# A change to a kernel

A Trainium2 kernel in raw Bass. Each change is traced through the code before it is run; then its result is given, and at the end why.

## The inputs

The reference program's inputs, by name, type and shape:

~~~text
L0_attn_a_x: float32 [4, 512, 256]
L0_attn_a_log_decay: float32 [16]
L0_attn_a_Wq: float32 [256, 256]
L0_attn_a_Wk: float32 [256, 256]
L0_attn_a_Wv: float32 [256, 256]
L0_attn_a_Wo: float32 [256, 256]
L0_attn_a_Wg1: float32 [256, 16]
L0_attn_a_Wg2: float32 [16, 256]
L0_attn_a_norm_w: float32 [256]
L0_attn_b_Wq: float32 [256, 256]
L0_attn_b_Wk: float32 [256, 64]
L0_attn_b_Wv: float32 [256, 64]
L0_attn_b_Wout: float32 [256, 256]
L0_ffn_gate_weight: float32 [32, 256]
L0_ffn_gate_up_proj: float32 [32, 192, 256]
L0_ffn_down_proj: float32 [32, 256, 96]
~~~

## The kernel

This version passes the check below. Parts that the changes do not touch are left out, as marked.

~~~python
from contextlib import ExitStack, contextmanager
import concourse.bass as bass
import numpy as np
from concourse import mybir
F32 = mybir.dt.float32
F32R = mybir.dt.float32r
I32 = mybir.dt.int32
U32 = mybir.dt.uint32
ALU = mybir.AluOpType
ACT = mybir.ActivationFunctionType
AX = mybir.AxisListType
P = 128
B, N, D = 4, 512, 256
TT = N // P
NT = B * TT
KD = D // P
H, HD = 16, 16
# ... lines 18 to 20 left out
E, TOPK, KEEP = 32, 8, 0.8
RANKS = TOPK - 1
assert (TOPK - 1) / TOPK > KEEP
INTER = 96
QKV = D + 2 * KV * HD
ROW = D + 2 * E
ROOM = NT * P + P
DUMMY = E * ROOM
NOWHERE = 1 << 20
CLASSES = 4
COVERED = [int(n * TT * RANKS) + (E if n < B else 0) for n in (2, 3, 3.5, B)]
# ... lines 32 to 38 stand in the diff
PHASES = ((1, 24), (2, 28), (3, TILES - 52))
WIDE = E * 2 * INTER
AREA = 4 * TT * H * HD + TT * QKV + 3 * 4 * TT * KV * HD
PASSES = (("hi", "hi"), ("hi", "lo"), ("lo", "hi"))
@contextmanager
def signals(nc):
    given = []
    def sem(name):
        given.append(nc.alloc_semaphore(name))
        return given[-1]
    yield sem
    nc.clear_and_free_semaphores(given)
    nc.all_engine_barrier()
class Area:
    def __init__(self, nc, ctx, name, columns):
        ctx.enter_context(nc.sbuf_tensor(name, [P, columns], F32))
        self.nc, self.name, self.end = nc, name, nc.sbuf_base
        self.start = self.end - 4 * columns
class Placer:
    def __init__(self, area, use, at=None):
        self.area, self.use, self.at = area, use, area.start if at is None else at
# ... lines 60 to 65 left out
def loaded_parts(nc, ctx, name, shape):
    hi = ctx.enter_context(nc.sbuf_tensor(f"{name}_hi", shape, F32R))
    area = Area(nc, ctx, f"{name}_area", int(np.prod(shape[1:])))
    return Parts(hi, Placer(area, name).take("lo", shape, F32R)), Placer(area, name).take("raw", shape, F32)
class Steps:
    def __init__(self, eng, sem, base=0):
        self.eng, self.sem, self.base, self.n = eng, sem, base, 0
# ... lines 73 to 75 left out
    def settle(self):
        self.eng.wait_ge(self.sem, self.base + self.n)
class Parts:
    def __init__(self, hi, lo):
        self.hi, self.lo = hi, lo
    def __getitem__(self, i):
        return Parts(self.hi[i], self.lo[i])
def product(nc, out, stationary, moving, start, stop):
    pairs = [(s, m, sp, mp) for s, m in zip(stationary, moving) for sp, mp in PASSES]
    for i, (s, m, sp, mp) in enumerate(pairs):
        last = nc.tensor.matmul(out, s.hi if sp == "hi" else s.lo, m.hi if mp == "hi" else m.lo,
# ... lines 87 to 89 left out
def lightning(nc, X, ident, ps, d, area, routing, xs_dram, tables_loaded, first_loads, x_loaded, load_down):
    HH = H // KD
    QUADS = H // 4
    UNITS = QUADS * TT
    HT2 = TT // 2
    W = HT2 * P
    STEPS_AHEAD = UNITS // 2
    DRAIN = 11
    FINAL = 2 * QUADS + 2
    BY_ACT = 36
    SPREAD = ((0, 1), (2,), (4,), (5,), (6,), (3,), (7,), (8,), (9, 11), (10,), (12,), (13, 14), (15,), (16,))
    SPREAD_LAST = ((0, 1), (2,), (4,), (5,), (6,), (3,), (7,), (8,), (), (9, 11), (10,), (), (12,), (13,))
# ... lines 102 to 104 left out
    with ExitStack() as ctx:
        signal = ctx.enter_context(signals(nc))
        def sb(n, shape, dt=F32):
            return ctx.enter_context(nc.sbuf_tensor(f"a_{n}", shape, dt))
        def sem(n):
            return signal(f"a_{n}")
        def parts(n, shape):
# ... lines 112 to 128 left out
        left = sb("left", [P, 1])
# ... lines 130 to 177 left out
        y_ready, y_added = sem("y_ready"), sem("y_added")
# ... lines 179 to 191 left out
        def first(b):
            return isinstance(b, int) and b == 0
        def last(b):
# ... lines 195 to 198 left out
        def steps_at(unit):
            for f in range(B - 1):
                at, table = unit - (f + 1) * UNITS - FINAL, SPREAD_LAST if f == B - 2 else SPREAD
# ... lines 202 to 217 left out
        def scatters_at(unit):
            for k in range(sent_until(unit), sent_until(unit + 1)):
                yield k // routing.ALL, k % routing.ALL
            at = 2 * (unit - B * UNITS - 2 * QUADS)
# ... lines 222 to 224 left out
        def next_half(u, b):
            nth = u // STEPS_AHEAD + 1
# ... lines 227 to 235 left out
        def split_loaded(eng, loads, loaded):
            eng.wait_ge(loaded, 16 * len(loads))
            for w, raw, _ in loads:
                nc.scalar.copy(w.hi[:, :, :], raw[:, :, :]).then_inc(w_hi_done, 1)
        def split_rest(eng, loads, before):
            for i, (w, raw, _) in enumerate(loads):
                eng.wait_ge(w_hi_done, before + i + 1)
# ... lines 243 to 245 left out
        def _(sp):
# ... lines 247 to 255 left out
            sp.wait_ge(kv_sb, NT)
            load_down(sp)
        @block.tensor
        def _(pe):
# ... lines 260 to 348 left out
            def finish(n, q, b):
                c = TT * b + n
                if q == 1 and exists(c - 3):
# ... lines 352 to 354 left out
                    product(nc, ps[:, bank_y, D:2 * D], [og_t[:, k, :] for k in range(KD)],
                            [w_o[:, k, :] for k in range(KD)], True, True).then_inc(y_ready, 1)
# ... lines 357 to 403 left out
        def _(act):
# ... lines 405 to 433 left out
            def finish(n, q, b):
# ... lines 435 to 445 left out
                if q == 3 and exists(c - 2):
                    act.wait_ge(og_turned, c - 1)
                    if some(c - 2):
                        act.wait_ge(y_ready, c - 2)
# ... lines 450 to 494 left out
        def _(pool):
            def mask(u, b):
# ... lines 497 to 504 left out
                rows = head_rows[:, (q % 2) * 4:(q % 2) * 4 + 4][:, :, None].broadcast_to([P, 4, P])
                nc.gpsimd.tensor_tensor(q_mask[:, q % 2, :, :], src, rows, ALU.mult).then_inc(mask_ready, 1)
# ... lines 507 to 542 left out
        def _(dve):
# ... lines 544 to 593 left out
            def finish(n, q, b):
# ... lines 595 to 599 left out
                if q == 2 and exists(c - 3):
                    dve.wait_ge(y_ready, c - 2)
                    x = X[:, bass.ds(c - 3, 1), :]
                    nc.vector.tensor_tensor(x, x, ps[:, bank_y, D:2 * D][:, None, :], ALU.add).then_inc(y_added, 1)
# ... lines 604 to 612 left out
                if q == 2 and exists(c - 2):
                    rows = og[:, n % 2, :].rearrange("p (h e) -> p h e", e=HD)
# ... lines 615 to 621 left out
                if q == 3 and exists(c - 1):
                    dve.wait_ge(sq_ready, c)
                    nc.vector.tensor_reduce(ss[:, :], sq[:, :].rearrange("p (h e) -> p h e", e=HD),
                                            AX.X, ALU.add).then_inc(ss_ready, 1)
# ... lines 626 to 628 left out
                    nc.vector.tensor_scalar(ms[:, :], ss[:, :], 1.0 / HD, 1e-5, ALU.mult, ALU.add).then_inc(ms_ready, 1)
# ... lines 630 to 676 left out
class Norm:
    def __init__(self, nc, take, signal, name, xn, tiles=TT):
        def sb(n, shape):
            return take(f"{name}_{n}", shape, F32)
        def sem(n):
            return signal(f"{name}_{n}")
        self.nc, self.xn, self.tiles = nc, xn, tiles
        self.steps = 2 * tiles + 1
        self.stats = sb("stats", [P, tiles, 6])
        self.mean_var = sb("mean_var", [P, tiles, 2])
        self.eps = sb("eps", [P, tiles])
        self.var_eps = sb("var_eps", [P, tiles])
        self.root = sb("root", [P, tiles])
        self.rstd = sb("rstd", [P, tiles])
        self.root_ready = sem("root_ready")
        self.var_ready, self.rstd_ready = sem("var_ready"), sem("rstd_ready")
        self.xn_ready, self.turned = sem("xn_ready"), sem("turned")
        self.hi_ready, self.lo_ready = sem("hi_ready"), sem("lo_ready")
    def exponent(self, eng):
        self.nc.gpsimd.memset(self.root[:, :], -0.5).then_inc(self.root_ready, 1)
        eng.wait_ge(self.root_ready, 1)
    def statistics(self, eng, steps, f, x):
# ... lines 699 to 706 left out
        nc.vector.tensor_tensor(self.var_eps[:, :], self.mean_var[:, :, 1], self.eps[:, :],
                                ALU.add).then_inc(self.var_ready, 1)
    def invert(self, eng, f):
        eng.wait_ge(self.var_ready, f + 1)
        self.nc.gpsimd.tensor_tensor(self.rstd[:, :], self.var_eps[:, :], self.root[:, :],
                                     ALU.pow).then_inc(self.rstd_ready, 1)
    def scale(self, eng, f, x):
        if not (isinstance(f, int) and f == 0):
            eng.wait_ge(self.turned, KD * f)
        eng.wait_ge(self.rstd_ready, f + 1)
# ... lines 717 to 719 left out
    def turn(self, eng, f, k, ident, bank):
        eng.wait_ge(self.xn_ready, self.tiles * (f + 1))
# ... lines 722 to 725 left out
    def high(self, eng, f, k, xt, bank):
        eng.wait_ge(self.turned, KD * f + k + 1)
        self.nc.scalar.copy(xt.hi[:, k, :], bank[:, 0:self.tiles * P]).then_inc(self.hi_ready, 1)
    def low(self, eng, f, k, xt, bank):
        eng.wait_ge(self.hi_ready, KD * f + k + 1)
        self.nc.vector.tensor_tensor(xt.lo[:, k, :], bank[:, 0:self.tiles * P], xt.hi[:, k, :].bitcast(F32),
                                     ALU.subtract).then_inc(self.lo_ready, 1)
    def wait_low(self, eng, f, k):
        eng.wait_ge(self.lo_ready, KD * f + k + 1)
class Tables:
    def __init__(self, nc, sb):
        self.upper = sb("upper", [P, P])
        self.ones = sb("ones", [P, P])
        self.w_r = sb("w_r", [P, KD, E])
        self.pad_rows = sb("pad_rows", [P, ROW])
        self.iota = sb("iota", [P, 2])
        self.shift = sb("shift", [P, 2])
        self.dummy = sb("dummy_row", [P, 2])
        self.first = sb("first", [P, E])
        self.expert = sb("expert", [P, CLASSES * E])
        self.first_row = sb("first_row", [P, E])
        self.carry = sb("carry", [P, E])
        self.slot = sb("slot", [P, TT])
class Routing:
# ... lines 750 to 753 left out
    RINGS = 2
    ALL = TT * RANKS
    def __init__(self, nc, take, signal, name, X, ident, tables, rows, xt, tab, pads, index):
        def sb(n, shape, dt=F32):
            return take(f"{name}_{n}", shape, dt)
        def sem(n):
            return signal(f"{name}_{n}")
        self.nc, self.X, self.ident, self.tables = nc, X, ident, tables
        self.rows, self.xt, self.tab, self.pads, self.index = rows, xt, tab, pads, index
# ... lines 763 to 782 left out
        self.kept = sb("kept", [P, TT, RANKS])
# ... lines 784 to 791 left out
        self.before = sb("before", [P, TT + 1, E])
        self.place = self.found
        self.placed8 = self.cum
        self.count = sb("count", [P, 2, E])
# ... lines 796 to 807 left out
        self.nth = self.own[:, 0, 0:TT, :]
# ... lines 809 to 811 left out
        self.row = sb("row", [P, 2])
# ... lines 813 to 820 left out
        self.counted, self.listed, self.padded = sem("counted"), sem("listed"), sem("padded")
# ... lines 822 to 824 left out
        self.most = STORED - 1
    CONSTANTS = 5
    def set_constants(self):
        nc = self.nc
        nc.vector.memset(self.prob[:, :, E:], -1.0).then_inc(self.const_set, 1)
        nc.vector.memset(self.key[:, :, RANKS:], -1.0).then_inc(self.const_set, 1)
# ... lines 831 to 843 left out
    def scatter(self, pool, f, k, xs):
        t, r = k // RANKS, k % RANKS
        if k == 0:
            pool.wait_ge(self.index_ready, f + 1)
        self.nc.gpsimd.indirect_dma_start(
            xs, bass.IndirectOffsetOnAxis(self.index[:, f, t, r:r + 1].bitcast(U32), 0),
            self.x_rows(f)[:, t, :], None, bounds_check=self.most, oob_is_err=True).then_inc(self.scattered[f], 16)
# ... lines 851 to 896 left out
    def vector(self, dve, step, f, banks):
        nc, tables = self.nc, self.tables
# ... lines 899 to 902 left out
        if step == 0:
# ... lines 904 to 909 left out
            nc.vector.tensor_scalar(self.var_eps[:, :], self.mean_var[:, :, 1], 1e-5, None,
                                    ALU.add).then_inc(self.var_ready, 1)
        if step == 2:
# ... lines 913 to 915 left out
            rows = self.x_rows(f)
# ... lines 917 to 938 left out
        if step == 8:
# ... lines 940 to 957 left out
            nc.vector.tensor_reduce(self.total[:, :], self.best[:, :, :], AX.X,
                                    ALU.add).then_inc(self.chosen_ready, 1)
# ... lines 960 to 999 left out
        if step == 12:
# ... lines 1001 to 1011 left out
            nc.vector.tensor_scalar(self.index[:, f, :, :], self.placed8[:, :, 0:RANKS], -1.0, None,
                                    ALU.add).then_inc(self.index_ready, 1)
            if f == B - 1:
                dve.wait_ge(self.counted, f + 1)
                nc.vector.tensor_scalar(self.pads[:, :], self.count[:, 0, :], -1.0, None, ALU.add).then_inc(self.padded, 1)
# ... lines 1017 to 1019 left out
        for n, (after, tiles) in enumerate(PHASES):
# ... lines 1021 to 1031 left out
    def count_tiles(self, dve, f):
        nc, tables = self.nc, self.tables
# ... lines 1034 to 1046 left out
    def list_tiles(self, dve, step, n, tiles):
        nc, tables = self.nc, self.tables
        steps = Steps(dve, self.lst)
        steps.n = self.lst_n
        final = n == len(PHASES) - 1
# ... lines 1052 to 1093 left out
        if step == 16:
# ... lines 1095 to 1116 left out
            nc.vector.tensor_tensor(self.tab[:, n, 2:4], self.row[:, :], tables.dummy[:, :], ALU.add).then_inc(self.listed, 1)
        self.lst_n = steps.n
    def wait_tiles(self, eng, n):
        eng.wait_ge(self.listed, n + 1)
class Results:
    RING = 2
    FOLDS = RANKS.bit_length()
    def __init__(self, nc, sem, X, ys, slots, parts, y_dram):
        self.nc, self.X, self.ys, self.slots, self.parts, self.y_dram = nc, X, ys, slots, parts, y_dram
        self.scattered = [sem(f"scattered{i}") for i in range(RESULTS)]
        self.loaded = [sem(f"loaded{i}") for i in range(self.RING)]
        self.folded, self.added = sem("folded"), sem("added")
        self.most = NT * P * RANKS - 1
    def at(self, u):
        return (u - TILES // 2) % RESULTS
    def wait_free(self, eng, u):
        if u >= RESULTS:
            eng.wait_ge(self.scattered[self.at(u)], 32 * (u // RESULTS))
    def wait_scattered(self, eng, pairs):
        for u in range(max(0, pairs - RESULTS), pairs):
            eng.wait_ge(self.scattered[self.at(u)], 32 * (u // RESULTS + 1))
    def scatter(self, pool, u):
        i = self.at(u)
        for j in range(2):
            self.nc.gpsimd.indirect_dma_start(
                self.y_dram, bass.IndirectOffsetOnAxis(self.slots[:, i, j:j + 1].bitcast(U32), 0), self.ys[:, i, j, :],
                None, bounds_check=self.most, oob_is_err=False).then_inc(self.scattered[i], 16)
    def load(self, sp, t):
        if t >= self.RING:
            sp.wait_ge(self.added, t - self.RING + 1)
        rows = self.y_dram[t * P * RANKS:(t + 1) * P * RANKS, :].rearrange("(p r) n -> p r n", r=RANKS)
        sp.dma_start(self.parts[:, t % self.RING, :, :], rows).then_inc(self.loaded[t % self.RING], 16)
    def add(self, dve, t):
        dve.wait_ge(self.loaded[t % self.RING], 16 * (t // self.RING + 1))
        parts, left = self.parts[:, t % self.RING, :, :], RANKS
        for fold in range(self.FOLDS):
            pairs, left = left // 2, (left + 1) // 2
            self.nc.vector.tensor_tensor(parts[:, 0:pairs, :], parts[:, 0:pairs, :], parts[:, left:left + pairs, :],
# ... lines 1155 to 1162 stand in the diff
    GU = 2 * INTER
    FLUSH = 4
# ... lines 1165 to 1170 stand in the diff
        signal = ctx.enter_context(signals(nc))
        def sb(n, shape, dt=F32):
            return ctx.enter_context(nc.sbuf_tensor(f"{name}_{n}", shape, dt))
        def sem(n):
            return signal(f"{name}_{n}")
        xs = sb("xs", [P, RING, 2, ROW])
# ... lines 1177 to 1180 left out
        loaded = [sem(f"loaded{i}") for i in range(RING)]
        turned, xt_sb, gu_ready, silu_done = sem("turned"), sem("xt_sb"), sem("gu_ready"), sem("silu_done")
        h_zero, h_ready, h_turned, ht_sb = sem("h_zero"), sem("h_ready"), sem("h_turned"), sem("ht_sb")
        down_ready, y_ready, pads_stored = sem("down_ready"), sem("y_ready"), sem("pads_stored")
# ... lines 1185 to 1193 left out
        def from_list(eng, engine, u, first, most):
            n, at = place(u)
            if at == 0:
                routing.wait_tiles(eng, n)
            return nc.values_load_multi_w_load_instructions(
                routing.tab[at:at + 1, n, first:first + 2], engines=[engine], min_val=0, max_val=most,
                skip_runtime_bounds_check_because="the list is clipped to the experts and their rows")[1]
        def experts_of(eng, engine, u):
            return from_list(eng, engine, u, 0, E - 1)
        def rows_of(sp, u):
            return from_list(sp, mybir.EngineType.SP, u, 2, STORED - P)
        @block.sync
        def _(sp):
            def load(u):
                n, at = place(u)
# ... lines 1209 to 1219 stand in the diff
                    sp.wait_ge(routing.padded, 1)
                rows = nc.values_load_multi_w_load_instructions(
                    routing.pads[0:1, first:first + count], engines=[mybir.EngineType.SP], min_val=0,
                    max_val=DUMMY - P, skip_runtime_bounds_check_because="an expert has at most every token")[1]
                for row in rows:
                    sp.dma_start(xs_dram[bass.ds(row, P), :],
                                 routing.tables.pad_rows[:, :]).then_inc(pads_stored, 16)
            def load_results(t):
                if t == 0 or LOADED[t] > LOADED[t - 1]:
                    results.wait_scattered(sp, LOADED[t])
                results.load(sp, t)
                if out_rows is not None and t >= results.RING:
                    store(t - results.RING)
# ... lines 1233 to 1247 stand in the diff
                sp.wait_ge(out_stored, 16 * NT)
        @block.tensor
        def _(pe):
            def turn(u):
                pe.wait_ge(loaded[u % RING], 32 * (u // RING + 1))
                if u >= 2:
                    pe.wait_ge(xt_sb, u - 1)
                for j in range(2):
                    for k in range(KD):
                        o = (KD * j + k) * P
                        ins = nc.tensor.transpose(ps[:, bank_x[u % 2], o:o + P], xs[:, u % RING, j, k * P:(k + 1) * P],
                                                  ident[:, :])
                ins.then_inc(turned, 1)
            def gate_up(u):
                experts = experts_of(pe, mybir.EngineType.PE, u)
# ... lines 1263 to 1280 left out
            def down(u, experts):
                pe.wait_ge(ht_sb, u + 1)
                if u >= 2:
                    pe.wait_ge(y_ready, u - 1)
# ... lines 1285 to 1304 left out
        def _(act):
# ... lines 1306 to 1319 left out
                    act.wait_ge(down_ready, u - 1)
                nc.scalar.copy(hts[:, u % 2, :], ps[:, bank_h, 0:2 * P]).then_inc(ht_sb, 1)
            def keep_result(u):
                act.wait_ge(down_ready, u + 1)
                results.wait_free(act, u)
                nc.scalar.copy(results.ys[:, results.at(u), :, :],
                               ps[:, bank_y[u % 2], :].rearrange("p (j n) -> p j n", j=2)).then_inc(y_ready, 1)
            for step, f in steps_at(0):
                routing.scalar(act, step, f, bank_route)
            for u in range(PAIRS + FLUSH):
                if u < PAIRS:
                    keep_x(u)
                if 0 <= u - 1 < PAIRS:
                    silu(u - 1)
                if 0 <= u - 4 < PAIRS:
                    keep_result(u - 4)
                if 0 <= u - 2 < PAIRS:
                    keep_hidden(u - 2)
                for step, f in steps_at(u) if u > 0 else ():
                    routing.scalar(act, step, f, bank_route)
        @block.vector
        def _(dve):
# ... lines 1342 to 1351 stand in the diff
                else:
                    dve.wait_ge(h_zero, 1)
                for j in range(2):
                    share = xs[:, u % RING, j, bass.ds(experts[j] + D, 1)]
# ... lines 1356 to 1360 left out
            for u in range(PAIRS + 6 * TT):
                if 0 <= u - 1 < PAIRS:
                    gated(u - 1)
                for step, f in steps_at(u):
                    routing.vector(dve, step, f, bank_route)
                for t in adds_at(u):
                    results.add(dve, t)
# ... lines 1368 to 1374 stand in the diff
                for f, k in scatters_at(u):
                    routing.scatter(pool, f, k, xs_dram)
# ... lines 1377 to 1384 stand in the diff
    GROUP = TT * 2
    UNITS = KV * GROUP
    ROT = D + KV * HD
    HEADS = H + KV
    STEPS = UNITS // 2
    RING = 4
# ... lines 1391 to 1393 left out
    with ExitStack() as ctx:
        signal = ctx.enter_context(signals(nc))
        def sb(n, shape, dt=F32):
            return ctx.enter_context(nc.sbuf_tensor(f"b_{n}", shape, dt))
        def sem(n):
            return signal(f"b_{n}")
# ... lines 1400 to 1413 left out
        root = sb("root", [P, 2, TT])
        warm = sb("warm", [P, 1])
        xn = work[:, 0:TT * D].rearrange("p (t n) -> p t n", t=TT)
# ... lines 1417 to 1423 stand in the diff
        heads = sb("heads", [P, TT, D])
        in_turn = Placer(turned_area, "b_turned")
        heads_t = Parts(in_turn.take("hi", [P, KD, 2 * P], F32R), in_turn.take("lo", [P, KD, 2 * P], F32R))
        assert nc.sbuf_base <= PARTS_AT
# ... lines 1428 to 1441 left out
        y_ready, y_added = sem("y_ready"), sem("y_added")
        w_loaded, w_hi_done, w_lo_done = sem("w_loaded"), sem("w_hi_done"), sem("w_lo_done")
        VEC = norm.steps + 6 * TT
        FINISH = 10
        bank_values, bank_out = 6, 7
# ... lines 1447 to 1453 stand in the diff
                  (sin[:, :, :].rearrange("p t n -> p (t n)"), d["sin"])]
        raw_q = raw[:, :, 0:D]
        raw_k = raw[:, :, D:ROT]
# ... lines 1457 to 1460 left out
        def first(b):
            return isinstance(b, int) and b == 0
        def last(b):
            return isinstance(b, int) and b == B - 1
        def x_of(f):
            return X[:, bass.ds(f * TT, TT), :]
        def turn_bank(f, i):
            return 0 if first(f) and i < LATE and i % 2 == 1 else 4
# ... lines 1469 to 1472 left out
        def steps_at(slot, b):
            table = ROUTE_LAST if last(b) else ROUTE
            if b >= 1 and slot in table:
                for step in (table[slot], table[slot] + 1) if slot == UNITS - 1 else (table[slot],):
                    for part in routing.PARTS.get(step, (step,)):
                        yield part, b - 1
        def slots_of(spans, slot):
            at = 0
            for begin, end, each in spans:
                if begin <= slot < end:
                    return range(at + (slot - begin) * each, at + (slot - begin + 1) * each)
                at += (end - begin) * each
            return range(0)
        def scatters_at(slot, b):
            if b == B - 2:
                for k in slots_of(((2, 10, 1), (17, 27, 2)), slot):
                    yield 0, k
            if last(b):
                for k in slots_of(((0, 10, 1), (12, 21, 2)), slot):
# ... lines 1492 to 1503 stand in the diff
            for b in range(B):
                body(b, b < B - 1)
        @block.sync
        def _(sp):
# ... lines 1508 to 1517 stand in the diff
            load_down(sp)
        @block.tensor
        def _(pe):
            def prepare(slot, f):
                if slot == 6:
                    if not first(f):
                        pe.wait_ge(q_parts, PAIRS * f)
# ... lines 1525 to 1538 left out
            def turn(f, i):
# ... lines 1540 to 1545 left out
                elif turn_bank(f, i) == turn_bank(f, i - 1):
                    pe.wait_ge(q_parts, PAIRS * f + i)
# ... lines 1548 to 1551 left out
                for t in range(TT):
                    rows = q_stack[:, t * H + 2 * i:t * H + 2 * i + 2, :].rearrange("p r c -> p (r c)")
# ... lines 1554 to 1560 left out
            def logits(u, b):
                g, st, jp = u // GROUP, u // 2 % TT, u % 2
                if u % GROUP == 0:
                    pe.wait_ge(q_parts, PAIRS * b + 2 * g + 2)
# ... lines 1565 to 1570 left out
                for j in range(2):
                    rows = slice(j * SRC, (j + 1) * SRC)
# ... lines 1573 to 1611 left out
            def project(y, b):
# ... lines 1613 to 1619 left out
                ins.then_inc(y_ready, 1)
# ... lines 1621 to 1631 left out
            def body(b, more):
                for u in range(UNITS):
# ... lines 1634 to 1646 left out
                    for step, f in steps_at(u, b):
                        if step == 4:
                            pe.wait_ge(qkv_sb, TT * min(b + 2, B))
                            pe.wait_ge(q_parts, PAIRS * (b + 1))
# ... lines 1651 to 1661 left out
        def _(act):
# ... lines 1663 to 1683 left out
            def q_out(f, i):
                act.wait_ge(q_turned, PAIRS * f + i + 1)
                nc.scalar.copy(q_t[:, i, :], ps[:, turn_bank(f, i), :]).then_inc(q_parts, 1)
            def finish(slot, b):
                if slot in (5, 8):
                    y = 0 if slot == 5 else 1
                    act.wait_ge(heads_turned, 2 * b + y + 1)
                    if y == 1:
                        act.wait_ge(y_ready, 2 * b + 1)
                    nc.scalar.copy(heads_t.hi[:, :, :],
                                   heads_bank(y, b).rearrange("p (k n) -> p k n", k=KD)).then_inc(heads_hi, 1)
            def body(b, more):
                for u in range(UNITS):
                    if not first(b):
                        finish(u, b - 1)
                    if u - 1 in AFTER:
                        q_out(b, LATE + AFTER.index(u - 1))
# ... lines 1701 to 1708 stand in the diff
                                         scale=float(HD) ** -0.5).then_inc(exp_done, 1)
                    for step, f in steps_at(u, b):
                        routing.scalar(act, step, f, banks_route)
            act.wait_ge(w_loaded, 16)
# ... lines 1713 to 1722 left out
        def _(pool):
            def prepare(slot, f):
                if slot == 1 and not first(f):
# ... lines 1726 to 1729 left out
                                            ALU.pow).then_inc(rrms_ready, 1)
            def body(b, more):
                for u in range(UNITS):
                    if more:
# ... lines 1734 to 1741 stand in the diff
            norm.exponent(pool)
            routing.exponent(pool)
            nc.gpsimd.memset(root[:, :, :], -0.5).then_inc(root_set, 1)
            norm.invert(pool, 0)
            nc.gpsimd.memset(v_pad[:, :, :, :], 0.0).then_inc(zeroed, 1)
# ... lines 1747 to 1757 stand in the diff
            half = HD // 2
            def rotate(t, f, steps):
                def table(v, o, n):
                    return v[:, t, None, o:o + n].broadcast_to([P, HEADS, n])
                rows, cos_term, sin_term = (v[:, t, 0:ROT].rearrange("p (h e) -> p h e", e=HD)
                                            for v in (raw, term1, term2))
                if first(f) and t == 0:
                    dve.wait_ge(const_loaded, 16 * len(consts))
                dve.wait_ge(qkv_sb, TT * f + t + 1)
                if t > 0 or not first(f):
                    steps.settle()
                steps(nc.vector.tensor_tensor(cos_term, rows, table(cos, 0, HD), ALU.mult))
                steps(nc.vector.tensor_tensor(sin_term[:, :, 0:half], rows[:, :, half:HD], table(sin, 0, half),
                                              ALU.mult))
                steps(nc.vector.tensor_tensor(sin_term[:, :, half:HD], rows[:, :, 0:half], table(sin, half, half),
                                              ALU.mult))
                steps.settle()
            def prepare(slot, f, done):
                steps = Steps(dve, vec, f * VEC)
                steps.n = done
                if slot == 0:
                    dve.wait_ge(results.added, TT * (f + 1))
                    norm.statistics(dve, steps, f, x_of(f))
                if slot == 5:
                    if not first(f):
                        dve.wait_ge(q_turned, PAIRS * f)
# ... lines 1784 to 1792 left out
                if slot == 10 + TT:
                    steps.settle()
                    nc.vector.tensor_scalar(mean_sq[:, 0, :], ssq[:, 0, :], 1.0 / D, 1e-6, ALU.mult, ALU.add)
                    nc.vector.tensor_scalar(mean_sq[:, 1, :], ssq[:, 1, :], 1.0 / (KV * HD), 1e-6, ALU.mult,
                                            ALU.add).then_inc(mean_ready, 1)
# ... lines 1798 to 1851 left out
            def add_out(y, b):
                dve.wait_ge(y_ready, 2 * b + y + 1)
                x = X[:, bass.ds(b * TT + 2 * y, 2), :]
                nc.vector.tensor_tensor(x, x, project_bank(y, b).rearrange("p (t n) -> p t n", t=2),
                                        ALU.add).then_inc(y_added, 1)
# ... lines 1857 to 1910 left out
def program(nc, d, out):
    x_rows = d["x"].rearrange("b (t p) n -> p (b t) n", p=P)
    out_rows = out.rearrange("b (t p) n -> p (b t) n", p=P)
    with ExitStack() as ctx:
        signal = ctx.enter_context(signals(nc))
        def sb(n, shape, dt=F32):
            return ctx.enter_context(nc.sbuf_tensor(n, shape, dt))
        X = sb("X", [P, NT, D])
# ... lines 1919 to 1922 left out
        w_d = {use: Placer(area, use).take("w_d", [P, E * D], F32) for use in ("f", "g")}
        tables = Tables(nc, sb)
        rows = sb("route_rows", [P, Routing.RINGS, TT, ROW])
        turned_area = Area(nc, ctx, "turned_area", KD * N)
        route_xt = Placer(turned_area, "route").take("xt", [P, KD, N], F32)
        tab = sb("tab", [P, len(PHASES), 4], I32)
        pads = sb("pads", [P, E], I32)
# ... lines 1930 to 1935 stand in the diff
        x_loaded = [signal(f"x_loaded{i}") for i in range(2)]
        tables_loaded, pad_loaded = signal("tables_loaded"), signal("pad_loaded")
        gu_loaded, dummy_stored = signal("gu_loaded"), signal("dummy_stored")
        down_loaded = {use: signal(f"down_loaded_{use}") for use in ("f", "g")}
        loads = [(tables.upper[:, :], d["upper"]), (tables.w_r[:, :, :].rearrange("p k n -> p (k n)"), d["Wr"]),
                 (tables.iota[:, :], d["iota"]), (tables.first_row[:, :], d["first_row"]),
                 (tables.carry[:, :], d["carry"]),
                 (tables.shift[:, :], d["shift"]), (tables.dummy[:, :], d["dummy"]), (tables.first[:, :], d["first"]),
                 (tables.expert[:, :], d["expert"]), (tables.ones[:, :], d["all_ones"]), (tables.slot[:, :], d["slot"])]
        Routing.TABLES = len(loads)
        def load_down(sp, use):
            sp.dma_start(w_d[use][:, :], d["Wdown"]).then_inc(down_loaded[use], 16)
        def first_loads(sp, part):
            if part == 0:
                sp.dma_start(X[:, 0:TT, :], x_rows[:, 0:TT, :]).then_inc(x_loaded[0], 16)
                return
            sp.dma_start(X[:, TT:NT, :], x_rows[:, TT:NT, :]).then_inc(x_loaded[1], 16)
            for dst, src in loads:
                sp.dma_start(dst, src).then_inc(tables_loaded, 16)
            sp.dma_start(tables.pad_rows[:, :], d["pad_rows"]).then_inc(pad_loaded, 16)
            sp.dma_start(w_gu[:, :, :], d["Wgu"].rearrange("p (k n) -> p k n", k=KD)).then_inc(gu_loaded, 16)
            sp.wait_ge(pad_loaded, 16)
            sp.dma_start(xs_dram[DUMMY:STORED, :].rearrange("(b p) n -> p b n", p=P),
                         tables.pad_rows[:, None, :].broadcast_to([P, E, ROW])).then_inc(dummy_stored, 16)
# ... lines 1960 to 1965 stand in the diff
                    yield step, B - 2
                return
            at = u - len(listed) if held and u >= placed else u
            if at < len(together):
                for step in together[at]:
                    yield step, B - 1
        def scatters_at(u, scattered):
            left = (Routing.ALL - scattered) // 2
            if u < left:
                yield B - 2, scattered + 2 * u
                yield B - 2, scattered + 2 * u + 1
            at = 2 * (u - max(left, placed))
            if left <= u and 0 <= at < Routing.ALL:
                yield B - 1, at
                yield B - 1, at + 1
# ... lines 1981 to 1988 stand in the diff
                    yield v
# ... lines 1990 to 2004 stand in the diff
                eng.wait_ge(down_loaded[use], 16)
                eng.wait_ge(dummy_stored, 16)
            return wait
        for use in ("f", "g"):
            with signals(nc) as of_routing, ExitStack() as held:
                def take(n, shape, dt=F32):
# ... lines 2011 to 2017 stand in the diff
                    scattered = 4
                else:
                    attention(nc, X, ident, ps, d, area, turned_area, routing, xs_dram, held_results, lambda sp: load_down(sp, "g"))
                    scattered = 18
                final = use == "g"
# ... lines 2023 to 2029 stand in the diff
    return np.ascontiguousarray(w.reshape(KD, P, -1).transpose(1, 0, 2).reshape(P, -1))
def columns(w, n):
    out = np.zeros((w.shape[0], n), w.dtype)
    out[:, :w.shape[1]] = w
    return out
def constants():
# ... lines 2036 to 2041 left out
    c["left"] = (P - 1 - i).astype(f)[:, None].copy()
# ... lines 2043 to 2051 left out
    c["expert"] = np.broadcast_to(np.tile(np.arange(E), CLASSES).astype(f), (P, CLASSES * E)).copy()
# ... lines 2053 to 2093 left out
~~~

## The check

Each version is built for the chip and then run in the instruction-level simulator with its race detector on. The run must end, and the outputs must be finite and agree with the reference within bounds. A version can fail by a data race, a semaphore race, a deadlock, NaN or inf, wrong values, a read of memory that it has not written, or a refusal by the build. The simulator fills memory that was never written with NaN and refuses most reads of bytes that still belong to an earlier tile.

## Change 1, to the kernel above

~~~diff
--- before.py
+++ after.py
@@ -32,7 +32,7 @@
 STORED = DUMMY + E * P
 PARTS_AT = 212960
 RESULTS = 19
-LATER = 11
+IN_EXPERTS = 6
 RESULTS_AT = PARTS_AT - RESULTS * 2 * D * 4
 TILES = NT * RANKS + E
 COVERED[-1] = TILES
@@ -1155,8 +1155,46 @@
                                          ALU.add).then_inc(self.folded, 1)
             dve.wait_ge(self.folded, self.FOLDS * t + fold + 1)
         self.nc.vector.tensor_tensor(self.X[:, t, :], self.X[:, t, :], parts[:, 0, :], ALU.add).then_inc(self.added, 1)
+class Gathered:
+    RING = Results.RING
+    FOLDS = Results.FOLDS
+    def __init__(self, nc, sem, X, ys, parts, y_rows, index):
+        self.nc, self.X, self.ys, self.parts, self.y_rows, self.index = nc, X, ys, parts, y_rows, index
+        self.stored = [sem(f"stored{i}") for i in range(RESULTS)]
+        self.loaded = [sem(f"gathered{i}") for i in range(self.RING)]
+        self.folded, self.added = sem("g_folded"), sem("g_added")
+        self.most = STORED - 1
+    def at(self, u):
+        return u % RESULTS
+    def wait_free(self, eng, u):
+        if u >= RESULTS:
+            eng.wait_ge(self.stored[self.at(u)], 32 * (u // RESULTS))
+    def wait_stored(self, eng, pairs):
+        for u in range(max(0, pairs - RESULTS), pairs):
+            eng.wait_ge(self.stored[self.at(u)], 32 * (u // RESULTS + 1))
+    def store(self, sp, u, rows):
+        i = self.at(u)
+        for j, row in enumerate(rows):
+            sp.dma_start(self.y_rows[bass.ds(row, P), :], self.ys[:, i, j, :]).then_inc(self.stored[i], 16)
+    def gather(self, pool, t, r):
+        i = t % self.RING
+        if r == 0 and t >= self.RING:
+            pool.wait_ge(self.added, t - self.RING + 1)
+        self.nc.gpsimd.indirect_dma_start(
+            self.parts[:, i, r, :], None, self.y_rows,
+            bass.IndirectOffsetOnAxis(self.index[:, t // TT, t % TT, r:r + 1].bitcast(U32), 0),
+            bounds_check=self.most, oob_is_err=True).then_inc(self.loaded[i], 16)
+    def add(self, dve, t):
+        dve.wait_ge(self.loaded[t % self.RING], 16 * RANKS * (t // self.RING + 1))
+        parts, left = self.parts[:, t % self.RING, :, :], RANKS
+        for fold in range(self.FOLDS):
+            pairs, left = left // 2, (left + 1) // 2
+            self.nc.vector.tensor_tensor(parts[:, 0:pairs, :], parts[:, 0:pairs, :], parts[:, left:left + pairs, :],
+                                         ALU.add).then_inc(self.folded, 1)
+            dve.wait_ge(self.folded, self.FOLDS * t + fold + 1)
+        self.nc.vector.tensor_tensor(self.X[:, t, :], self.X[:, t, :], parts[:, 0, :], ALU.add).then_inc(self.added, 1)
 def experts(nc, ident, ps, name, routing, w_gu, w_d, xs_dram, results, steps_at, scatters_at, results_at, loads_at,
-            adds_at, out_rows, wait_weights):
+            adds_at, gathers_at, out_rows, wait_weights):
     RING = 8
     PAIRS = TILES // 2
     LAST = len(PHASES) - 1
@@ -1165,6 +1203,8 @@
     PADS_AT = 11
     PADS = 4
     PADS_EVERY = 2
+    BEHIND = 11
+    gathered = isinstance(results, Gathered)
     assert PADS_AT + PADS_EVERY * (E // PADS - 1) < (TILES - PHASES[-1][1]) // 2
     LOADED = [COVERED[sum(t >= n for n in (2 * TT, 3 * TT, 3 * TT + TT // 2))] // 2 for t in range(NT)]
     with ExitStack() as ctx:
@@ -1209,11 +1249,14 @@
                 if at == 0:
                     for f in range(PHASES[n][0] + 1):
                         sp.wait_ge(routing.scattered[f], 16 * routing.ALL)
-                    if n == LAST:
+                    if n == LAST and not gathered:
                         sp.wait_ge(pads_stored, 16 * E)
                 if u >= RING:
                     sp.wait_ge(h_ready, u - RING + 1)
-                for j, row in enumerate(rows_of(sp, u)):
+                rows = rows_of(sp, u)
+                if gathered:
+                    kept[u] = rows
+                for j, row in enumerate(rows):
                     sp.dma_start(xs[:, u % RING, j, :], xs_dram[bass.ds(row, P), :]).then_inc(loaded[u % RING], 16)
             def store_pads(first, count):
                 if first == 0:
@@ -1233,15 +1276,21 @@
             def store(t):
                 sp.wait_ge(results.added, t + 1)
                 sp.dma_start(out_rows[:, t, :], results.X[:, t, :]).then_inc(out_stored, 16)
+            kept = {}
             wait_weights(sp)
             for u in range(PAIRS + 6 * TT):
                 if u < PAIRS:
                     load(u)
+                if gathered and 0 <= u - BEHIND < PAIRS:
+                    sp.wait_ge(y_ready, u - BEHIND + 1)
+                    results.store(sp, u - BEHIND, kept.pop(u - BEHIND))
                 nth = (u - PADS_AT) // PADS_EVERY
-                if (u - PADS_AT) % PADS_EVERY == 0 and 0 <= nth < E // PADS:
+                if not gathered and (u - PADS_AT) % PADS_EVERY == 0 and 0 <= nth < E // PADS:
                     store_pads(PADS * nth, PADS)
                 for t in loads_at(u):
                     load_results(t)
+            if gathered:
+                results.wait_stored(sp, PAIRS)
             if out_rows is not None:
                 for t in range(NT - results.RING, NT):
                     store(t)
@@ -1342,10 +1391,12 @@
             def gated(u):
                 experts = experts_of(dve, mybir.EngineType.DVE, u)
                 dve.wait_ge(loaded[u % RING], 32 * (u // RING + 1))
-                results.wait_free(dve, u)
-                i = results.at(u)
-                for j in range(2):
-                    nc.vector.tensor_copy(results.slots[:, i, j:j + 1], xs[:, u % RING, j, bass.ds(experts[j] + D + E, 1)])
+                if not gathered:
+                    results.wait_free(dve, u)
+                    i = results.at(u)
+                    for j in range(2):
+                        nc.vector.tensor_copy(results.slots[:, i, j:j + 1],
+                                              xs[:, u % RING, j, bass.ds(experts[j] + D + E, 1)])
                 dve.wait_ge(silu_done, u + 1)
                 if u >= 2:
                     dve.wait_ge(h_turned, u - 1)
@@ -1368,7 +1419,7 @@
         @block.gpsimd
         def _(pool):
             routing.most = nc.gpsimd.to_reg(STORED - 1)
-            results.most = nc.gpsimd.to_reg(NT * P * RANKS - 1)
+            results.most = nc.gpsimd.to_reg(STORED - 1 if gathered else NT * P * RANKS - 1)
             for u in range(PAIRS + FLUSH):
                 for step, f in steps_at(u):
                     routing.gpsimd(pool, step, f)
@@ -1377,8 +1428,11 @@
                 for v in results_at(u):
                     pool.wait_ge(y_ready, v + 1)
                     results.scatter(pool, v)
-            if out_rows is None:
-                results.wait_scattered(pool, PAIRS - LATER)
+                for t in gathers_at(u):
+                    if t == 0 or LOADED[t] > LOADED[t - 1]:
+                        results.wait_stored(pool, LOADED[t])
+                    for r in range(RANKS):
+                        results.gather(pool, t, r)
 def attention(nc, X, ident, ps, d, area, turned_area, routing, xs_dram, results, load_down):
     PAIRS = H // 2
     SRC = 4 * HD
@@ -1417,7 +1471,6 @@
         norm = Norm(nc, sb, signal, "ln", xn)
         q_t = sb("q_t", [P, PAIRS, N], F32R)
         k_t = sb("k_t", [P, KV, N], F32R)
-        assert nc.sbuf_base <= RESULTS_AT + (RESULTS - LATER) * 2 * D * 4
         probs = sb("probs", [P, RING, 2, N])
         enc = sb("enc", [P, N])
         rsum = sb("rsum", [P, TT, G])
@@ -1447,7 +1500,6 @@
         banks_route = [ps[:, 4, :], ps[:, 5, :], ps[:, 4, :], ps[:, 7, :]]
         ROUTE = {10: 0, 11: 1, 12: 2, 16: 4, 17: 5, 18: 6, 19: 3, 20: 7, 22: 8, 24: 9, 26: 10, 29: 11, 30: 12, 31: 13}
         ROUTE_LAST = {10: 0, 11: 1, 12: 2, 13: 4, 14: 5, 15: 6, 16: 3, 17: 7, 18: 8, 19: 9, 20: 10, 21: 11, 22: 12, 23: 13, 24: 14}
-        LATE_PAIRS = range(TILES // 2 - LATER, TILES // 2)
         block = ctx.enter_context(nc.Block())
         consts = [(w_out_raw[:, :, :].rearrange("p k n -> p (k n)"), d["Wout"]),
                   (cos[:, :, :].rearrange("p t n -> p (t n)"), d["cos"]),
@@ -1492,12 +1544,14 @@
                     yield 1, k
                 for k in slots_of(((23, UNITS, 2),), slot):
                     yield 2, k
-        def results_at(slot, b):
-            if b < 0:
-                for i in slots_of(((0, 7, 1), (17, 19, 2)), slot):
-                    yield LATE_PAIRS[i]
+        def gathers_at(slot, b):
+            first = {-1: IN_EXPERTS, 0: 2 * TT, 1: 3 * TT}
+            spans = {-1: ((0, 7, 1), (17, 24, 1)), 0: ((1, 29, 1),), 1: ((1, 29, 1),)}
+            if b in spans:
+                for k in slots_of(spans[b], slot):
+                    yield first[b] + k // RANKS, k % RANKS
         def adds_at(slot, b):
-            sums = {-1: {9: 4, 16: 5, 26: 6, 30: 7}, 0: {1: 8, 3: 9, 13: 10, 28: 11}, 1: {13: 12, 23: 13, 27: 14, 31: 15}}
+            sums = {-1: {12: 6, 30: 7}, 0: {10: 8, 17: 9, 24: 10, 31: 11}, 1: {10: 12, 17: 13, 24: 14, 31: 15}}
             if b in sums and slot in sums[b]:
                 yield sums[b][slot]
         def batches(body):
@@ -1508,10 +1562,6 @@
             sp.dma_start(w_qkv_raw[:, :], d["WqkvB"]).then_inc(w_loaded, 16)
             for dst, src in consts:
                 sp.dma_start(dst, src).then_inc(const_loaded, 16)
-            for t in range(TT, NT):
-                if t == 3 * TT:
-                    results.wait_scattered(sp, TILES // 2)
-                results.load(sp, t)
             sp.wait_ge(q_turned, PAIRS * B)
             sp.wait_ge(k_turned, KV * B)
             sp.wait_ge(v_copied, KV * B)
@@ -1701,8 +1751,6 @@
                     if more:
                         prepare(u, b + 1)
                     act.wait_ge(logits_ready, UNITS * b + u + 1)
-                    if u == 0 and first(b):
-                        results.wait_scattered(act, TILES // 2)
                     if u >= RING or not first(b):
                         act.wait_ge(values_done, STEPS * b + u // 2 - 1)
                     nc.scalar.activation(probs[:, u % RING, :, :], ps[:, 2 * (u % 2):2 * (u % 2) + 2, :], ACT.Exp,
@@ -1734,8 +1782,8 @@
                         prepare(u, b + 1)
                     for step, f in steps_at(u, b):
                         routing.gpsimd(pool, step, f)
-                    for v in results_at(u, b):
-                        results.scatter(pool, v)
+                    for t, r in gathers_at(u, b):
+                        results.gather(pool, t, r)
                     for f, k in scatters_at(u, b):
                         routing.scatter(pool, f, k, xs_dram)
             routing.most = nc.gpsimd.to_reg(STORED - 1)
@@ -1747,11 +1795,11 @@
             pool.wait_ge(zeroed, 1)
             nc.gpsimd.memset(v_pad[:, :, :, HD:HD + 1], 1.0).then_inc(zeroed, 1)
             pool.wait_ge(root_set, 1)
-            results.most = nc.gpsimd.to_reg(NT * P * RANKS - 1)
+            results.most = nc.gpsimd.to_reg(STORED - 1)
             for slot in range(UNITS):
                 prepare(slot, 0)
-                for v in results_at(slot, -1):
-                    results.scatter(pool, v)
+                for t, r in gathers_at(slot, -1):
+                    results.gather(pool, t, r)
             batches(body)
         @block.vector
         def _(dve):
@@ -1930,6 +1978,7 @@
         index = sb("index", [P, B, TT, RANKS], I32)
         xs_dram = nc.dram_tensor("expert_rows", (STORED, ROW), F32, kind="Internal").ap()
         y_dram = nc.dram_tensor("result_rows", (NT * P * RANKS, D), F32, kind="Internal").ap()
+        y_rows = nc.dram_tensor("expert_results", (STORED, D), F32, kind="Internal").ap()
         slots = sb("result_slots", [P, RESULTS, 2], I32)
         ys = nc.alloc_sbuf_tensor_at("ys", [P, RESULTS, 2, D], F32, offset=RESULTS_AT)
         parts = nc.alloc_sbuf_tensor_at("parts", [P, Results.RING, RANKS, D], F32, offset=PARTS_AT)
@@ -1960,6 +2009,8 @@
         together = ((0, 1, 2, 4, 5, 6, 3, 7), (8,), (9, 11), (10, 12), (13,), (14,), (15,), (16,))
         placed = 1 + max(u for u, steps in enumerate(together) if 12 in steps)
         listed = ((14,), (15,), (16,))
+        GATHERS_AT = 50
+        SUMS_AT = (55, 58, 61, 64, 68, 71)
         def steps_at(u, held):
             if held and placed <= u < placed + len(listed):
                 for step in listed[u - placed]:
@@ -1981,8 +2032,10 @@
         def early_pairs(scattered):
             return 2 if (Routing.ALL - scattered) // 2 <= placed + 1 else 0
         def results_at(u, scattered, last):
+            if not last:
+                return
             left = max((Routing.ALL - scattered) // 2, placed)
-            pairs = TILES // 2 if last else TILES // 2 - LATER
+            pairs = TILES // 2
             early = early_pairs(scattered)
             if u == left - 1:
                 for v in range(early):
@@ -1990,15 +2043,24 @@
             if u == left + Routing.ALL // 2:
                 for v in range(early, pairs):
                     yield v
+        def gathers_at(u, last):
+            for t in range(0 if last else IN_EXPERTS):
+                if u == GATHERS_AT + 3 * t:
+                    yield t
         def sums_at(u, last):
-            first, every, count = (59, 3, NT) if last else (66, 2, TT)
+            if not last:
+                for t, at in enumerate(SUMS_AT):
+                    if u == at:
+                        yield t
+                return
+            first, every, count = 59, 3, NT
             at = u - first
             if at >= 0 and at % every != every - 1:
                 t = at // every * (every - 1) + at % every
                 if t < count:
                     yield t
         def loads_at(u, last):
-            return sums_at(u - 3, last)
+            return sums_at(u - 3, last) if last else ()
         def weights_ready(use):
             def wait(eng):
                 eng.wait_ge(gu_loaded, 16)
@@ -2011,7 +2073,10 @@
                     return held.enter_context(nc.sbuf_tensor(n, shape, dt))
                 routing = Routing(nc, take, of_routing, f"{use}_route", X, ident, tables, rows, route_xt, tab, pads,
                                   index)
-                results = Results(nc, lambda n: signal(f"{use}_result_{n}"), X, ys, slots, parts, y_dram)
+                if use == "f":
+                    results = Gathered(nc, lambda n: signal(f"{use}_result_{n}"), X, ys, parts, y_rows, index)
+                else:
+                    results = Results(nc, lambda n: signal(f"{use}_result_{n}"), X, ys, slots, parts, y_dram)
                 if use == "f":
                     lightning(nc, X, ident, ps, d, area, routing, xs_dram, tables_loaded, first_loads, x_loaded,
                               lambda sp: load_down(sp, "f"))
@@ -2023,7 +2088,8 @@
                 experts(nc, ident, ps, use, routing, w_gu, w_d[use], xs_dram, results,
                         lambda u: steps_at(u, not final),
                         lambda u: scatters_at(u, scattered), lambda u: results_at(u, scattered, final),
-                        lambda u: loads_at(u, final), lambda u: sums_at(u, final), out_rows if final else None,
+                        lambda u: loads_at(u, final), lambda u: sums_at(u, final), lambda u: gathers_at(u, final),
+                        out_rows if final else None,
                         weights_ready(use))
                 held_results = results
 def halves(w):
~~~

### Trace

1. The hunks in order:
- `LATER` goes and `IN_EXPERTS = 6` comes.
- Class `Gathered` adds 19 `stored` and 2 `gathered` semaphores, stores tiles of `ys` into `y_rows`, gathers into `parts` and adds into `X`.
- `experts` gains `gathers_at`, `BEHIND = 11` and `gathered`.
- On SP, the `pads_stored` wait and `store_pads` become conditional. `kept` holds row values, and a store and a final `wait_stored` are added.
- On DVE the copy into `slots` is skipped when gathered.
- On Pool, `most` becomes `STORED - 1` and gathers replace the tail wait.
- `attention` drops an assert, `LATE_PAIRS`, the SP loads and an ACT wait. It gains `gathers_at` and new `adds_at` slots.
- `program` adds the DRAM tensor `y_rows` and new schedules, and use "f" takes `Gathered`.

2. Constants. RANKS = 7, NT = 16, E = 32, so TILES = 144 and PAIRS = 72. COVERED is 88, 116, 130, 144. `LOADED` is 44 for t below 8, 58 for t = 8 to 11, 65 for 12 and 13, and 72 for 14 and 15. ROOM = 2176, DUMMY = 69632, STORED = 73728.

3. Can ACT and SP wait on each other over `ys`? ACT's `keep_result(19)` waits `stored[0]` for 32, which comes from the two stores of pair 0 at SP trip 11. That trip first runs `load(11)`, which waits `h_ready` 4, then `y_ready` 1. Neither needs result 19. In the middle, result 43 needs the store of pair 24 at SP trip 35, and `load(35)` needs gated pair 27. The last, result 71, needs the store of pair 52 at trip 63. Each dependency points to an earlier pair, so no ring closes here.

4. Can the phase waits block SP? Pair 26 opens the last phase and waits `scattered[0..3]`. Pool scatters batch 2 in trips 0 to 11, from 4 to 28, and batch 3 in trips 12 to 25. Pool does not wait `y_ready` there, since `results_at` returns nothing for "f". Store 14 runs at SP trip 25, before the block. Pair 12 needs batch 2, sent by Pool trip 11. These waits are met.

5. Gathers in the "f" experts. Pool trip 50 gathers t = 0 after `wait_stored(pool, 44)`, which covers pairs 25 to 43. Pair 43 is stored at SP trip 54, where `load(54)` waits `h_ready` 47, given by DVE at trip 47. DVE's first sum is at trip 55, after `gated(54)`, so DVE is not yet blocked. For t = 2, Pool trip 56 waits `added` 1, from DVE trip 55. For t = 5, Pool trip 65 waits `added` 4, from DVE trip 64. The last sum is at 71. Pool's range is 76, so all six are issued.

6. Does the count of a gather reach the right value? Seven DMAs each add 16, and `add` waits `16 * RANKS * (t // self.RING + 1)`: 112 for t = 0 and 1, 224 for t = 2 and 3. The next gathers on a ring slot wait for `added`, so increments of two rounds do not mix. The DMA page asks for the full increment before the data is used, and that wait supplies it.

7. Gathers in attention. t = 6 takes slots 0 to 6 and waits `added` 5. t = 7 takes slots 17 to 23 and waits `added` 6, given by DVE slot 12. Its sum is in slot 30. In b = 0, t = 8 starts at slot 1 and needs 7, and t = 9 at slot 8 needs 8. t = 10 at slot 15 needs 9, which slot 10 gives. t = 11 at slot 22 needs 10, from slot 17. In b = 1 the same pattern ends with t = 15 in slot 31. `prepare` at slot 0 needs `added` 8, 12 and 16 for f = 1, 2, 3, each available by then.

8. Can attention buffers overwrite live `ys`? The removed assert kept the late results above the buffers allocated before `probs`. SP now runs `results.wait_stored(sp, PAIRS)` before "f" experts end, so every read of the last 19 pairs of `ys` has completed. `assert nc.sbuf_base <= PARTS_AT` still protects `parts`. The overlap is harmless.

9. Operands of the new DMAs. Source `ys[:, i, j, :]` is [128, 256] against `y_rows[bass.ds(row, P), :]`, also [128, 256]. The gather writes [128, 256] by [128, 1] indices, issued from Pool as an indirect DMA must be. `index` holds the row used by the scatter into `xs_dram`, and `y_rows` has the same STORED rows, so names and rows match. Whether unused list entries name distinct dummy blocks is decided by lines left out.

10. `kept` keeps at most 12 pairs, 24 row values, on SP at once. The Trainium skill does not say how many registers an engine offers, so nothing is concluded.

11. The pads. Formerly, from SP trip 11, `store_pads` wrote 128 rows of `pad_rows` from each expert's count, and pair 26 waited `pads_stored` for 16 * 32. Now `if not gathered and ...` removes all of them in "f". Who then writes the tail of an expert's last tile? The scatter writes only rows of chosen tokens. `first_loads` writes only `xs_dram[DUMMY:STORED, :]`. No other printed line writes `expert_rows`, and "f" is its first use, so nothing older lies there.

12. Are such rows read? TILES = NT * RANKS + E reserves one partial tile per expert, and ROOM has P spare rows. An expert with, say, 300 rows has tiles at 0, 128 and 256, and the last covers 44 written and 84 unwritten rows. `load(u)` copies `xs_dram[bass.ds(row, P), :]` as 128 whole rows of 320 columns with no mask. Counts that are all multiples of 128 would be needed to avoid this, which routed tokens do not give.

13. What do the rows do next? Never written DRAM holds NaN in the simulator. If no check stops it first, the DMA carries it to `xs`, PE's `transpose` reads all 128 partitions, ACT copies the result into `xts`, and the gate, `share` and down product read it. In the good case NaN stays in its own token rows, and the gather never picks those rows from `y_rows`. That protects the final output, but the check also counts NaN on the way. The TensorE page describes a transpose as a matmul with identity; if the product were formed arithmetically, NaN times zero would also spoil the good rows.

14. Use "g" still stores pads and waits for them, and its slots are written in `gated`. Its `results_at` covers 72 pairs, with loads three trips before sums. Nothing new there precedes the finding.

15. Weighing. The waits and counts of the gather path close. The certain event is in "f" experts from the last phase on: partial tiles bring unwritten rows of `expert_rows` into the compute. Being DRAM filled with NaN and moved by a legal, in-bounds DMA, it should be met as NaN on the way; a report as a read of unwritten memory is the nearest alternative. The forecast is a failure by NaN.

Verdict before the run: it produces NaN or inf (chance of passing: 17 in 100).

### Result

The version produced NaN or inf.

~~~text
NonfiniteError: expert_rows has 5120 nan elements, 12.5%
~~~

## Trying a fix

Steps 11 and 12 found this fault: `expert_rows` lacks its pads in use "f". One 128 by 320 tile has 40960 elements, so 5120, or 12.5%, are 16 unwritten rows. Both the pad stores and the wait before the last phase must return; gathering does not replace them.

~~~diff
--- before.py
+++ after.py
@@ -1250,5 +1250,5 @@
                     for f in range(PHASES[n][0] + 1):
                         sp.wait_ge(routing.scattered[f], 16 * routing.ALL)
-                    if n == LAST and not gathered:
+                    if n == LAST:
                         sp.wait_ge(pads_stored, 16 * E)
                 if u >= RING:
@@ -1286,5 +1286,5 @@
                     results.store(sp, u - BEHIND, kept.pop(u - BEHIND))
                 nth = (u - PADS_AT) // PADS_EVERY
-                if not gathered and (u - PADS_AT) % PADS_EVERY == 0 and 0 <= nth < E // PADS:
+                if (u - PADS_AT) % PADS_EVERY == 0 and 0 <= nth < E // PADS:
                     store_pads(PADS * nth, PADS)
                 for t in loads_at(u):
~~~

Eight calls at SP trips 11 to 25 store 32 pad blocks; pair 26 waits for 16 * 32. `padded` comes from DVE trip 3, so no wait ring forms, and pads stay above token rows. At trip 11 four pad rows join 22 kept values, a modest register risk. Hidden until now may be two stores to one dummy block of `y_rows`, if the unprinted list repeats a row. A pass is likelier than not. Chance of passing: 77 in 100.

The patched version passed the check.

The run confirms that restoring the pad stores and their wait removes the NaN, and no race, deadlock or register refusal appeared; the patched version was not run on a chip. It cures the fault: the rows are written before the last phase reads them. That the pads start just above each expert's token rows rests on `count`, whose computation is in lines left out. The two hunks were not tested apart. It gives up the change's removal of the pads in use "f" and keeps the stores, gathers and `kept`.

## Why change 1 failed

A load of a whole tile needs every row written first, whether or not a later step uses the row. The rule comes from the check, which fills unwritten memory with NaN. Before the change, `store_pads` wrote the rows after each expert's tokens, and the `pads_stored` wait ordered those stores before pair 26.

On a chip (not run) the rows would hold leftover bytes. Token rows appear to stay separate and `gather` picks no tail row, but what a transpose does to a NaN in a neighbouring row is not settled here, so harm is unclear.

The trace in hindsight. The forecast of the trace was right. Steps 11 and 12 decided it.

Step 7 is false in "waits `added` 6, given by DVE slot 12": the sum of t = 5 at experts trip 71 makes `added` 6, and slot 12 makes it 7. Step 14 is false in "loads three trips before sums": `sums_at(u - 3, last)` puts a load at a trip numbered three higher than its sum.

Step 9 left the list's unused entries to left-out lines, and step 10 left the register count open. The patched version was built and ran with the kept rows and the pad rows together, and no race on `y_rows` was reported. Step 13's doubt about spread through the transpose stays open, since no run carried the NaN past `expert_rows`.

To carry over. When a change switches off a padding store with its wait, check whether whole-tile loads still read the rows that only this store wrote, even if no later step uses their results.
